# A change to a kernel

A Trainium2 kernel in raw Bass. Each change is traced through the code before it is run; then its result is given, and at the end why.

## The inputs

From the reference program:

~~~python
kernel_name = 'mk_adaln_ffn_d2_seqx_r8_3f1e5d'
~~~

The reference program's inputs, by name, type and shape:

~~~text
x: float32 [64, 32, 512]
itok_B_78_3631: int32 [64]
itok_B_2_6: int32 [64]
L0_cond_log_dt: float32 [32]
L0_cond_C: float32 [32, 64, 2]
L0_cond_log_A_real: float32 [32, 64]
L0_cond_A_imag: float32 [32, 64]
L0_cond_D: float32 [32]
L0_ffn_w1: float32 [1792, 512]
L0_ffn_w1_scale: float32 [14, 4]
L0_ffn_w3: float32 [1792, 512]
L0_ffn_w3_scale: float32 [14, 4]
L0_ffn_w2: float32 [512, 1792]
L0_ffn_w2_scale: float32 [4, 14]
L1_cond_W_gate: float32 [1376, 512]
L1_cond_W_up: float32 [1376, 512]
L1_cond_W_down: float32 [512, 1376]
L1_cond_A_gate: float32 [1, 16, 16, 512]
L1_cond_B_gate: float32 [1, 16, 1376, 16]
L1_cond_A_up: float32 [1, 16, 16, 512]
L1_cond_B_up: float32 [1, 16, 1376, 16]
L1_cond_A_down: float32 [1, 16, 16, 1376]
L1_cond_B_down: float32 [1, 16, 512, 16]
L1_ffn_W: float32 [512, 512]
L1_ffn_b: float32 [512]
~~~

## The kernel

This version passes the check below. Parts that the changes do not touch are left out, as marked.

~~~python
from contextlib import ExitStack
import numpy as np
import concourse.bass as bass
from concourse import mybir
F32 = mybir.dt.float32
F32R = mybir.dt.float32r
BF16 = mybir.dt.bfloat16
I32 = mybir.dt.int32
ALU = mybir.AluOpType
ACT = mybir.ActivationFunctionType
AX = mybir.AxisListType
P = 128
BATCH, HEADS, L = 64, 32, 512
TOK = BATCH * HEADS
KB = L // P
NT = 4
# ... lines 17 to 21 left out
NC0 = NF0 // 2
NC1 = -(-NF1 // 2)
EXP, RANK = 16, 16
GB = P // RANK
NG = BATCH // GB
NSUB = TOK // P
GT = GB * HEADS
# ... lines 29 to 44 left out
def build(nc, x_t, par, d_row, length, idx, w0, sc0, w1, tab_a, tab_l, tab_bd, wq, bias, rowbase, out):
    with ExitStack() as top:
        scope = [top]
        def sb(name, shape, dt=F32):
            return scope[0].enter_context(nc.sbuf_tensor(name, shape, dt))
        def sem(name):
            return top.enter_context(nc.semaphore(name))
        krev = [nc.dram_tensor(n, (HEADS, KROW), F32, kind="Internal").ap() for n in ("krev_hi", "krev_lo")]
        ps_gu = [top.enter_context(nc.psum_tensor(f"ps_gu{i}", [P, 512], F32))[:] for i in range(3)]
        ps_d = top.enter_context(nc.psum_tensor("ps_d", [P, 4, 512], F32))
        ps_t = top.enter_context(nc.psum_tensor("ps_t", [P, 512], F32))
        G_BANK, U_BANK = (0, 2), (1, 0)
# ... lines 57 to 74 left out
        dn_hi = sb("dn_hi", [P, 2, L], F32R)
# ... lines 76 to 80 left out
        raw = sb("raw", [P, 2, 3, L])
        with ExitStack() as state_space:
# ... lines 83 to 91 left out
            kint = sb("kint", [P, 9 * HEADS], I32)
# ... lines 93 to 95 left out
        h_hi = sb("h_hi", [P, 2, TT], F32R)
        h_lo = sb("h_lo", [P, 2, TT], F32R)
        lmask = sb("lmask", [P, GT])
# ... lines 99 to 104 stand in the diff
        wsum = sb("wsum", [P, 1])
        wm = sb("wm", [P, 1])
        w_inv = sb("w_inv", [P, 1])
# ... lines 108 to 111 left out
        s_chain = sem("s_chain")
# ... lines 113 to 117 left out
        def mm3(pe, out_ap, st_hi, st_lo, mv_hi, mv_lo, start, stop, skip=False):
            pe.matmul(out_ap, st_hi, mv_hi, start=start, stop=False, skip_group_check=skip)
            pe.matmul(out_ap, st_hi, mv_lo, start=False, stop=False, skip_group_check=skip)
            return pe.matmul(out_ap, st_lo, mv_hi, start=False, stop=stop, skip_group_check=skip)
        s_par, s_drow, s_len, s_ix, s_rb, s_id = (sem(n) for n in ("s_par", "s_drow", "s_len", "s_ix", "s_rb", "s_id"))
        s_par2, s_kf, s_th, s_tl = (sem(n) for n in ("s_par2", "s_kf", "s_th", "s_tl"))
        r_row, r_next = sem("r_row"), sem("r_next")
        s_x = [sem(f"s_x{t}") for t in range(NT)]
        s_T = [sem(f"s_T{q}") for q in range(4)]
        s_sc0, s_xh, s_xl = sem("s_sc0"), sem("s_xh"), sem("s_xl")
        s_grid, s_sin, s_theta, s_trig, s_sf, s_kp, s_kh, s_kl, s_kz = (sem(n) for n in (
            "s_grid", "s_sin", "s_theta", "s_trig", "s_sf", "s_kp", "s_kh", "s_kl", "s_kz"))
        s_kw = [sem(f"s_kw{t}") for t in range(NT)]
        s_step, s_pw, s_mag, s_plink, s_den = (sem(n) for n in ("s_step", "s_pw", "s_mag", "s_plink", "s_den"))
        s_raw0, s_wsc, s_whg, s_wlg, s_whd, s_wld = ([sem(f"{n}{f}") for f in range(2)] for n in (
            "s_raw0_", "s_wsc", "s_whg", "s_wlg", "s_whd", "s_wld"))
        s_conv, s_cmul, s_yhi, s_ylo = sem("s_conv"), sem("s_cmul"), sem("s_yhi"), sem("s_ylo")
        s_g, s_u, s_silu, s_mul, s_hh, s_hl, s_d = ([sem(f"{n}{f}") for f in range(2)] for n in (
            "s_g", "s_u", "s_silu", "s_mul", "s_hh", "s_hl", "s_d"))
        s_ev, s_evk, s_x1h, s_x1l = sem("s_ev"), sem("s_evk"), sem("s_x1h"), sem("s_x1l")
        s_wall, s_wsum, e_zx = sem("s_wall"), sem("s_wsum"), sem("e_zx")
# ... lines 139 to 144 stand in the diff
        q_td, q_tev = sem("q_td"), sem("q_tev")
        e_b, e_cc, e_qm, e_wp, e_wm, e_wq, e_ss, e_am, e_rt, e_cl, e_qb, e_tp, e_qt = (sem(n) for n in (
            "e_b", "e_cc", "e_qm", "e_wp", "e_wm", "e_wq", "e_ss", "e_am", "e_rt", "e_cl", "e_qb", "e_tp", "e_qt"))
        e_w = [sem(f"e_w{i}") for i in range(2)]
        e_zf, e_xs, e_xt, e_y, e_yb, e_gb, e_op, e_od, e_out = (sem(n) for n in (
            "e_zf", "e_xs", "e_xt", "e_y", "e_yb", "e_gb", "e_op", "e_od", "e_out"))
        ss, am, ra, cc, dq = (sb(n, [P, NSUB]) for n in ("ss", "am", "ra", "cc", "dq"))
        with ExitStack() as layer0:
# ... lines 153 to 179 left out
            with ExitStack() as tables:
# ... lines 181 to 184 left out
                S = sb("S", [P, 2, HPT, NA])
# ... lines 186 to 206 left out
        lr_raw = sb("lr_raw", [P, 2, 6 * P])
        junk = sb("junk", [P, 2, L], BF16)
        b_hi = sb("b_hi", [P, 2, 2, 2 * P], F32R)
        ad_hi = sb("ad_hi", [P, 2, 2 * P], F32R)
        ad_lo = sb("ad_lo", [P, 2, 2 * P], F32R)
        b_lo = sb("b_lo", [P, 2, 2, 2 * P], F32R)
        td = sb("td", [P, TOK])
        CL = NC0 + NC1 - 1
        M1, ML = NC0 * NT, CL * NT
# ... lines 216 to 218 left out
        bd_raw, bd_lo = raw[:, 1, 0:2], raw_r[:, 1, 0:2]
        bd_hi = t_hi[:, :, 0:TT]
        bias_sb = raw[:, 1, 2]
        w_q = raw[:, 0, 0:2].rearrange("p a n -> p (a n)").bitcast(BF16).rearrange("p (k n) -> p k n", n=L)
        w_blk = [raw[:, i, 2] for i in range(2)]
        def q_t(t):
            return token_b[:, 2 * (t % 2):2 * (t % 2) + 2, 2 * TT * (2 + t // 2):2 * TT * (3 + t // 2)]
        def y_bank(s):
            return ps_gu[0] if s >= 4 and s % 2 else ps_gu[2]
        def y_row(s):
            return td[:, Y_SLOT[s] * TT:(Y_SLOT[s] + 1) * TT]
        def q_bank(t, j):
            if t >= 2:
# ... lines 232 to 238 stand in the diff
        def x_tile(a, t):
            return a[:, :, t * TT:(t + 1) * TT]
        def x_group(a, g):
            return a[:, :, g * GT:(g + 1) * GT]
# ... lines 243 to 252 left out
        def gather(pool, dst, table, group):
            return pool.indirect_dma_start(out=dst, out_offset=None, in_=table,
                                           in_offset=bass.IndirectOffsetOnAxis(ap=group, axis=0))
        with nc.Block() as block:
            @block.sync
            def _(sp):
# ... lines 259 to 266 left out
                for f in range(2):
                    sp.dma_start(raw[:, f].rearrange("p a n -> p (a n)"), w0[f]).then_inc(s_raw0[f], 16)
# ... lines 269 to 299 left out
                def weights(c):
                    for f in range(2):
                        sp.wait_ge(s_wlg[f], c)
                        sp.wait_ge(s_wld[f], c)
                        sp.dma_start(raw[:, f].rearrange("p a n -> p (a n)"),
                                     w0[bass.ds(c * 2 + f, 1)].rearrange("a p n -> p (a n)")).then_inc(s_raw0[f], 16)
                weights(1)
                sp.dma_start(rowb[:], rowbase).then_inc(s_rb, 16)
                with nc.allow_non_contiguous_dma(reason="512 small integers"):
                    for b in range(GB):
                        sp.dma_start(ixr[b * RANK:(b + 1) * RANK, :],
                                     bass.AP(tensor=idx.tensor, offset=b, ap=[[0, RANK], [GB, NG]])).then_inc(s_ix, 16)
# ... lines 312 to 315 left out
                sp.dma_start(w_all[:], wq.rearrange("p k n -> p (k n)")).then_inc(s_wall, 16)
                with sp.Fori(2, NC0) as c:
                    weights(c)
# ... lines 319 to 337 stand in the diff
                    sp.dma_start(w_blk[k % 2], wq[:, k]).then_inc(e_w[k % 2], 16)
                sp.wait_ge(e_wq, KB)
                sp.dma_start(bias_sb, bass.AP(tensor=bias.tensor, offset=0, ap=[[0, P], [1, L]])).then_inc(e_b, 16)
# ... lines 341 to 345 left out
            def _(pool):
# ... lines 347 to 387 left out
                pool.tensor_scalar(den, den, 0.5, 0.0, ALU.mult, ALU.add).then_inc(s_den, 1)
# ... lines 389 to 394 left out
                pool.affine_select(out=lm, in_=lm, compare_op=ALU.is_ge, fill=0.0, base=0,
                                   pattern=[[-RANK, GB], [0, HEADS]], channel_multiplier=1).then_inc(s_grid, 1)
                pool.wait_ge(s_grid, 5)
                pool.affine_select(out=lm, in_=lm, compare_op=ALU.is_ge, fill=0.0, base=RANK - 1,
                                   pattern=[[RANK, GB], [0, HEADS]], channel_multiplier=-1).then_inc(s_grid, 1)
                pool.memset(ident_f[:], 0.0).then_inc(s_id, 1)
                pool.wait_ge(s_id, 1)
                pool.affine_select(out=ident_f[:], in_=ident_f[:], compare_op=ALU.not_equal, fill=1.0, base=0,
# ... lines 403 to 406 left out
                pool.wait_ge(s_rb, 16)
                pool.tensor_scalar(ixr[:], ixr[:], float(RANK), 0.0, ALU.mult, ALU.add).then_inc(r_row, 1)
                pool.wait_ge(r_row, 1)
# ... lines 410 to 415 stand in the diff
                        pool.wait_ge(c_tr[g % 2], g // 2)
                    gather(pool, ar_raw[:, g % 2], tab_a, rows0[:, g:g + 1]).then_inc(c_a[g % 2], 16)
                def step(t):
                    for g in range(2):
                        gather(pool, lr_raw[:, g], tab_l, rows[:, 2 * t + g:2 * t + g + 1]).then_inc(r_l, 16)
                def lora_down_rows(t):
                    for g in range(2):
# ... lines 423 to 436 stand in the diff
                    pool.wait_ge(r_bl, c * NT + (NT - M1))
                    pool.wait_ge(r_lt, c * NT + (NT - M1))
                    pool.sem_inc(r_turn, 1)
                    step(0)
                def whole(t):
                    for s in range(4 * t, 4 * t + 4):
                        if s in ON_VECTOR:
                            continue
# ... lines 445 to 452 stand in the diff
                        pool.wait_ge(r_bl, RL + t + 1)
                        pool.wait_ge(r_lt, RL + t + 1)
                        step(t + 1)
# ... lines 456 to 463 left out
            def _(pe):
                def state_sums(t):
                    pe.wait_ge(s_sf, 3 * (t + 1))
                    pe.matmul(pk[:, t], onehot[:], dm[:, t % 2], start=True, stop=True)
                    for h in range(HPT):
                        last = pe.matmul(pk[:, t, h, :], S[:, t % 2, h, :], Fm[:, t % 2, h, :], start=False, stop=True,
                                         skip_group_check=True)
                    last.then_inc(s_kp, 1)
# ... lines 472 to 476 left out
                def conv(t):
                    pe.wait_ge(s_xl, t + 1)
                    for q in range(4):
# ... lines 480 to 493 left out
                        for i in range(2):
                            hh = 2 * q + i
                            for d in range(KB):
                                lags = slice(L - P * (d + 1), L - P * d)
                                h = t * HPT + hh
                                last = mm3(pe, bank[:, i, d:KB, :], toep_hi[:, hh, lags], toep_lo[:, hh, lags],
# ... lines 500 to 502 left out
                def chunk(c, first, last_chunk):
                    for t in range(NT):
# ... lines 505 to 507 left out
                        for f in range(2):
# ... lines 509 to 512 left out
                            for k in range(KB):
                                mv = (a_hi[:, k, t * TT:(t + 1) * TT], a_lo[:, k, t * TT:(t + 1) * TT])
                                last = mm3(pe, ps_gu[G_BANK[f]], gu_hi[:, f, 0, k], gu_lo[:, f, 0, k], *mv,
# ... lines 516 to 521 left out
                            for k in range(KB):
                                mv = (a_hi[:, k, t * TT:(t + 1) * TT], a_lo[:, k, t * TT:(t + 1) * TT])
                                last = mm3(pe, ps_gu[U_BANK[f]], gu_hi[:, f, 1, k], gu_lo[:, f, 1, k], *mv,
# ... lines 525 to 530 left out
                        for f in range(2):
# ... lines 532 to 538 left out
                            for k in range(KB):
                                last = mm3(pe, ps_d[:, k], dn_hi[:, f, k * P:(k + 1) * P], dn_lo[:, f, k * P:(k + 1) * P],
                                           h_hi[:, f], h_lo[:, f], start=(f == 0), stop=(f == 1), skip=True)
                            last.then_inc(s_d[f], 1)
                def first_group(u):
# ... lines 544 to 549 left out
                    for j in range(2 * KB):
                        last = pe.transpose(first_bank[u][j // KB][:, (j % KB) * P:(j % KB + 1) * P],
# ... lines 552 to 561 left out
                def transposes(u, n):
                    pe.wait_ge(c_a[u], n * 16 + 16)
                    past(pe, c_al[u], n)
                    for j in range(2 * KB):
                        last = pe.transpose(a_bank[u][:, j * P:(j + 1) * P], ar_raw[:, u, j * P:(j + 1) * P], ident_f[:])
                    last.then_inc(c_tr[u], 1)
                def pair(i, last_pair):
                    for u in range(2):
                        first = isinstance(i, int) and i == 0
                        if first and u:
                            pe.wait_ge(s_ev, M1)
# ... lines 573 to 577 left out
                        for w in range(2):
                            for k in range(KB):
                                if w == 0 and k == 0:
                                    pe.wait_ge(s_x1l, 2 * i + (u + 1))
                                last = mm3(pe, t_bank[u][:, w], ar_hi[:, u, w * KB + k], ar_lo[:, u, w * KB + k],
                                           a_hi[:, k, at], a_lo[:, k, at], start=(k == 0), stop=(k == KB - 1), skip=True)
                        last.then_inc(c_tp[u], 1)
                pair(0, False)
                with pe.Fori(1, NG // 2 - 1) as i:
                    pair(i, False)
                pair(NG // 2 - 1, True)
                def gate_up(bank, w, f, slot, t, b_ready):
                    at = slice(t * TT, (t + 1) * TT)
                    for k in range(KB):
                        mm3(pe, bank, gu_hi[:, f, w, k], gu_lo[:, f, w, k], a_hi[:, k, at], a_lo[:, k, at],
                            start=(k == 0), stop=(k == KB - 1))
                    pe.wait_ge(r_bl, b_ready)
                    for g in range(2):
                        at = slice((2 * t + g) * GT, (2 * t + g + 1) * GT)
                        wn = slice(w * P, (w + 1) * P)
                        last = mm3(pe, bank[:, g * GT:(g + 1) * GT], b_hi[:, slot, g, wn], b_lo[:, slot, g, wn],
# ... lines 599 to 631 stand in the diff
                    pe.wait_ge(r_bdl, t + 1)
                    for s in range(4):
                        sl = slice(s * P, (s + 1) * P)
                        last = mm3(pe, ps_d[:, s], td_hi[:, sl], td_lo[:, sl], bd_hi[:, s // 2], bd_lo[:, s // 2],
# ... lines 636 to 685 stand in the diff
                    for s in range(4 * t + 2 * half, 4 * t + 2 * half + 2):
                        rows_s = slice(s * P, (s + 1) * P)
                        for a in (a_hi, a_lo):
                            for k in range(KB):
                                last = pe.matmul(ps_d[:, s % 4, k * P:(k + 1) * P], a[:, k, rows_s], ident_r[:],
                                                 start=(a is a_hi and k == 0), stop=(a is a_lo), skip_group_check=True)
                        last.then_inc(e_xt, 1)
                def quantised(t):
                    if t >= 2:
                        pe.wait_ge(q_tev, RL + NT + 1)
# ... lines 696 to 702 stand in the diff
                            pe.wait_ge(e_qt, 2 * t + j - 1)
                        for n in range(2 * KB):
                            last = pe.transpose(q_bank(t, j)[:, n * P:(n + 1) * P], qb[:, j, n * P:(n + 1) * P], ident_b[:])
                        last.then_inc(e_tp, 1)
                def product(s):
                    t = s // 4
                    pe.wait_ge(e_qt, s // 2 + 1)
                    if s == 4:
                        pe.wait_ge(s_mul[1], tiles(1, ML + NT))
# ... lines 712 to 715 left out
                    for k in range(KB):
                        at = (s % 2) * L + k * P
                        last = pe.matmul(y_bank(s), q_t(t)[:, s % 4 // 2, at:at + P], w_q[:, k],
                                         start=(k == 0), stop=(k == KB - 1))
                    last.then_inc(e_y, 1)
# ... lines 721 to 732 stand in the diff
                pe.wait_ge(s_silu[1], tiles(1, ML))
                pe.wait_ge(s_wsum, 1)
                pe.wait_ge(s_id, 5)
# ... lines 736 to 742 stand in the diff
                    if t:
                        pe.wait_ge(s_silu[1], tiles(1, m))
                    if t == 3:
                        pe.wait_ge(e_yb, 4)
# ... lines 747 to 753 stand in the diff
                    if t:
                        lora_rows(t - 1)
# ... lines 756 to 771 left out
                        x_rows(t - 1, 1)
                    if t == 2:
# ... lines 774 to 785 stand in the diff
                product(8)
                product(9)
# ... lines 788 to 794 left out
            def _(act):
# ... lines 796 to 803 left out
                def x_high(t):
                    act.wait_ge(s_x[t], 16)
                    act.activation(x_tile(a_hi, t), x_tile(acc, t), ACT.Copy).then_inc(s_xh, 1)
                def kernel_high(t):
# ... lines 808 to 810 left out
                    act.activation(k_hi[:, t % 2], pk[:, t], ACT.Copy).then_inc(s_kh, 1)
# ... lines 812 to 888 left out
                def split(u, n):
                    act.wait_ge(c_tr[u], n + 1)
                    past(act, c_tp[u], n)
                    act.activation(ar_hi[:, u].rearrange("p k n -> p (k n)"), a_bank[u], ACT.Copy).then_inc(c_ah[u], 1)
                def pair(i, last_pair):
                    for u in range(2):
                        first = isinstance(i, int) and i == 0
                        if not (last_pair and u or first and not u):
                            split(1 - u, i + u)
                        act.wait_ge(c_tm[u], i + 1)
                        act.activation(t_hi[:, :, bass.ds(i * (2 * GT) + u * GT, GT)],
                                       tm[:, u].rearrange("p (a n) -> p a n", a=2), ACT.Copy).then_inc(c_th[u], 1)
                        if not last_pair:
                            at = bass.ds(i * (2 * GT) + (2 + u) * GT, GT)
                            act.activation(a_hi[:, :, at], x1b[:, :, at], ACT.Copy).then_inc(s_x1h, 1)
# ... lines 904 to 907 left out
                def gate(f, m):
                    act.wait_ge(s_g[f], tiles(f, m) + 1)
                    act.wait_ge(s_hl[f], tiles(f, m))
                    act.activation(s_act[:, f], ps_gu[G_BANK[f]], ACT.Silu).then_inc(s_silu[f], 1)
                def hidden_high(f, m, r):
                    act.wait_ge(s_mul[f], tiles(f, m) + 1)
                    act.wait_ge(s_d[1], m)
                    act.wait_ge(q_td, r + 1)
                    act.activation(h_hi[:, f], s_act[:, f], ACT.Copy).then_inc(s_hh[f], 1)
                def down_rows(nf, r):
                    act.wait_ge(r_lt, r + 1)
                    act.wait_ge(q_td, r + 1)
# ... lines 920 to 949 stand in the diff
                        r = c * NT + (t - M1)
                        last_tile = t == NT - 1
                        for f in range(2):
                            gate(f, m)
                            hidden_high(f, m, r)
                            if f == 0:
                                down_rows(2, r)
                            if last_tile:
                                act.wait_ge(s_u[f], tiles(f, m) + 1)
                                next_gate_up(f, c)
                        act.wait_ge(s_u[1], tiles(1, m) + 1)
                        b_split(2, r + 1)
                        if last_tile:
                            act.wait_ge(s_d[1], m + 1)
                            for f in range(2):
                                act.activation(dn_hi[:, f], raw[:, f, 2], ACT.Copy).then_inc(s_whd[f], 1)
                def bd_split(t):
                    act.wait_ge(r_bd, (t + 1) * 32)
                    act.wait_ge(s_u[1], tiles(1, ML) + 1)
                    if t:
                        act.wait_ge(q_bd, t)
                    act.activation(bd_hi, bd_raw, ACT.Copy).then_inc(r_bdh, 1)
                def td_high(t):
                    act.wait_ge(r_tdm, t + 1)
                    act.wait_ge(s_u[1], tiles(1, ML) + 1)
                    if t:
                        act.wait_ge(q_bd, t)
                    act.activation(td_hi, td[:, t * TT:(t + 1) * TT], ACT.Copy).then_inc(r_tdh, 1)
# ... lines 978 to 1069 left out
            def _(dve):
# ... lines 1071 to 1213 left out
                def chunk(c, first, last_chunk):
                    for t in range(NT):
# ... lines 1216 to 1240 left out
                        if last_chunk and t == NT - 1:
                            for u in range(2):
                                dve.wait_ge(c_ah[u], 1)
                                for w in range(2):
                                    sl = slice(w * KB, (w + 1) * KB)
# ... lines 1246 to 1251 left out
                        if last_chunk and t == NT - 1:
                            for b, n in ((0, GB), (GB, GB), (2 * GB, BATCH - 2 * GB)):
                                sl = slice(b, b + n)
# ... lines 1255 to 1313 left out
                def pair(i, last_pair):
                    for u in range(2):
                        first = isinstance(i, int) and i == 0
# ... lines 1317 to 1326 left out
                        if not last_pair:
                            ahead = bass.ds(i * (2 * GT) + (2 + u) * GT, GT)
                            dve.wait_ge(s_x1h, 2 * i + (u + 3))
                            dve.tensor_tensor(a_lo[:, :, ahead], x1b[:, :, ahead], a_hi[:, :, ahead].bitcast(F32),
                                              ALU.subtract).then_inc(s_x1l, 1)
# ... lines 1332 to 1339 left out
                def up(f, m):
                    dve.wait_ge(s_u[f], tiles(f, m) + 1)
                    dve.wait_ge(s_silu[f], tiles(f, m) + 1)
                    dve.tensor_tensor(s_act[:, f], s_act[:, f], ps_gu[U_BANK[f]], ALU.mult).then_inc(s_mul[f], 1)
                def hidden_low(f, m):
                    dve.wait_ge(s_hh[f], tiles(f, m) + 1)
                    dve.tensor_tensor(h_lo[:, f], s_act[:, f], h_hi[:, f].bitcast(F32), ALU.subtract).then_inc(s_hl[f], 1)
                def down_rows(nf, r):
                    dve.wait_ge(r_adh, r + 1)
                    dve.tensor_tensor(ad_lo[:, 0:nf].rearrange("p f n -> p (f n)"), ps_t[:, 0:2 * P * nf],
                                      ad_hi[:, 0:nf].rearrange("p f n -> p (f n)").bitcast(F32), ALU.subtract).then_inc(r_adl, 1)
                def td_add(t, r):
                    dve.wait_ge(q_td, r + 2)
                    ts = td[:, t * TT:(t + 1) * TT]
                    dve.tensor_tensor(ts, ts, ps_t[:], ALU.add).then_inc(q_tev, 1)
                def b_split(nf, before):
                    for f in range(nf):
                        dve.wait_ge(r_bh, before + f + 1)
# ... lines 1358 to 1386 stand in the diff
                        r = c * NT + (t - M1)
                        last_tile = t == NT - 1
                        for f in range(2):
                            up(f, m)
                            hidden_low(f, m)
                            if f == 0:
                                down_rows(2, r)
                            if last_tile:
                                next_gate_up(f, c)
                        b_split(2, c * (2 * NT) + (2 * (t - M1) + 2 - NT))
                        dve.wait_ge(s_d[1], m + 1)
                        zt = z[:, 4 * t:4 * t + 4]
                        dve.tensor_tensor(zt, zt, ps_d[:], ALU.add).then_inc(s_ev, 1)
# ... lines 1400 to 1403 left out
                def bd_split(t):
                    dve.wait_ge(r_bdh, t + 1)
                    dve.tensor_tensor(bd_lo, bd_raw, bd_hi.bitcast(F32), ALU.subtract).then_inc(r_bdl, 1)
# ... lines 1407 to 1538 left out
def kernel(**inputs):
# ... lines 1540 to 1542 left out
    def stack2(v):
        return np.concatenate([v, v], axis=0)
    def padded(v, axis, n):
        shape = list(v.shape)
        shape[axis] = n
        w = np.zeros(shape, v.dtype)
        w[tuple(slice(0, k) for k in v.shape)] = v
        return w
    def by_block(w, rows_reversed):
        w = w.reshape(-1, P, KB, P)
        if rows_reversed:
            w = w[..., ::-1]
        return w.transpose(0, 3, 2, 1).reshape(-1, P, KB * P)
# ... lines 1556 to 1562 stand in the diff
                                a["L0_cond_log_A_real"].T, a["L0_cond_A_imag"].T,
                                a["L0_cond_C"][..., 0].T, a["L0_cond_C"][..., 1].T], axis=1)),
        "d_row": a["L0_cond_D"][None, :],
        "length": a["itok_B_78_3631"],
        "idx": a["itok_B_2_6"],
        "w0": slots(a["L0_ffn_w1"], a["L0_ffn_w3"], a["L0_ffn_w2"], True),
        "sc0": np.concatenate([a["L0_ffn_w1_scale"], a["L0_ffn_w3_scale"], a["L0_ffn_w2_scale"].T], axis=1),
        "w1": slots(padded(a["L1_cond_W_gate"], 0, 2 * NC1 * P), padded(a["L1_cond_W_up"], 0, 2 * NC1 * P),
                    padded(a["L1_cond_W_down"], 1, 2 * NC1 * P), False)[half_first],
        "tab_a": np.stack([a["L1_cond_A_gate"][0], a["L1_cond_A_up"][0]], axis=2).reshape(EXP * RANK, 2 * L),
        "tab_l": np.concatenate([
            padded(np.stack([a["L1_cond_B_gate"][0], a["L1_cond_B_up"][0]], axis=1), 2, 2 * NC1 * P)
            .reshape(EXP, 2, 2 * NC1, P, RANK)[:, :, half_first].reshape(EXP, 2, NC1, 2, P, RANK).transpose(2, 0, 5, 3, 1, 4).reshape(NC1, EXP, RANK, 4 * P),
            padded(a["L1_cond_A_down"][0], 2, 2 * NC1 * P)
            .reshape(EXP, RANK, 2 * NC1, P)[:, :, half_first].reshape(EXP, RANK, NC1, 2 * P).transpose(2, 0, 1, 3)], axis=3).reshape(NC1 * EXP * RANK, 6 * P),
        "tab_bd": a["L1_cond_B_down"][0].transpose(0, 2, 1).reshape(EXP * RANK, L),
        "wq": a["L1_ffn_W"].T.reshape(KB, P, L).transpose(1, 0, 2),
# ... lines 1580 to 1585 stand in the diff
        v = np.ascontiguousarray(v)
        arrays["in_" + name] = v
        args.append(nc.dram_tensor("in_" + name, v.shape, mybir.dt.from_np(v.dtype), kind="ExternalInput").ap())
# ... lines 1589 to 1592 left out
~~~

## The check

Each version is built for the chip and then run in the instruction-level simulator with its race detector on. The run must end, and the outputs must be finite and agree with the reference within bounds. A version can fail by a data race, a semaphore race, a deadlock, NaN or inf, wrong values, a read of memory that it has not written, or a refusal by the build. The simulator fills memory that was never written with NaN and refuses most reads of bytes that still belong to an earlier tile.

## Change 1, to the kernel above

~~~diff
--- before.py
+++ after.py
@@ -99,6 +99,7 @@
         ident_f = sb("ident_f", [P, P])
         rows0 = sb("rows0", [P, NG], I32)
         rows = sb("rows", [P, NG], I32)
+        rows_h = sb("rows_h", [P, NG], I32)
         ident_b = sb("ident_b", [P, P], BF16)
         ident_r = sb("ident_r", [P, P], F32R)
         ones = sb("ones", [P, P])
@@ -139,6 +140,7 @@
         c_a, c_tr, c_ah, c_al, c_tp, c_tm, c_th, c_tl = ([sem(f"{n}{i}") for i in range(2)] for n in (
             "c_a", "c_tr", "c_ah", "c_al", "c_tp", "c_tm", "c_th", "c_tl"))
         r_l, r_lt, r_turn = sem("r_l"), sem("r_lt"), sem("r_turn")
+        r_lh = [sem(f"r_lh{i}") for i in range(2)]
         r_bh, r_bl, r_bl0, r_adh, r_adl = sem("r_bh"), sem("r_bl"), sem("r_bl0"), sem("r_adh"), sem("r_adl")
         r_tdm, r_tdh, r_tdl = sem("r_tdm"), sem("r_tdh"), sem("r_tdl")
         r_bd, r_bdh, r_bdl, q_bd = sem("r_bd"), sem("r_bdh"), sem("r_bdl"), sem("q_bd")
@@ -232,7 +234,9 @@
                 return (ps_gu[1], ps_t[:])[j].bitcast(BF16)
             return (ps_gu[2], ps_gu[1])[j].bitcast(BF16)
         def tiles(f, m):
-            return m - NT if f else m
+            return m if f else m - NT
+        def half_rows(t):
+            return lr_raw[:, :, t % 2 * 3 * P:t % 2 * 3 * P + 3 * P]
         def v_sub(t, i):
             return v_f[:, i] if t >= 2 else zf[:, i]
         o_rows = out.rearrange("b h n -> (b h) n")
@@ -319,19 +323,19 @@
                 for f in range(2):
                     sp.wait_ge(s_wlg[f], NC0)
                     sp.wait_ge(s_wld[f], NC0)
-                    sp.dma_start(raw[:, f].rearrange("p a n -> p (a n)"), w1[3 * f]).then_inc(s_raw0[f], 16)
-                sp.wait_ge(s_wlg[0], NC0 + 1)
-                sp.wait_ge(s_wld[0], NC0 + 1)
-                sp.dma_start(raw[:, 0].rearrange("p a n -> p (a n)"), w1[2]).then_inc(s_raw0[0], 16)
+                    sp.dma_start(raw[:, f].rearrange("p a n -> p (a n)"), w1[2 - f]).then_inc(s_raw0[f], 16)
+                sp.wait_ge(s_wlg[1], NC0 + 1)
+                sp.wait_ge(s_wld[1], NC0 + 1)
+                sp.dma_start(raw[:, 1].rearrange("p a n -> p (a n)"), w1[3]).then_inc(s_raw0[1], 16)
                 with sp.Fori(NC0 + 1, CL) as c:
                     for f in range(2):
-                        sp.wait_ge(s_wlg[f], c + (1 - f))
-                        sp.wait_ge(s_wld[f], c + (1 - f))
+                        sp.wait_ge(s_wlg[f], c + f)
+                        sp.wait_ge(s_wld[f], c + f)
                         sp.dma_start(raw[:, f].rearrange("p a n -> p (a n)"),
                                      w1[bass.ds(c * 2 + (2 + f - 2 * NC0), 1)].rearrange("a p n -> p (a n)")).then_inc(s_raw0[f], 16)
                 for f in range(2):
-                    sp.wait_ge(s_wlg[f], CL + 1 - f)
-                    sp.wait_ge(s_wld[f], CL + 1 - f)
+                    sp.wait_ge(s_wlg[f], CL + f)
+                    sp.wait_ge(s_wld[f], CL + f)
                 for k in range(KB):
                     if k >= 2:
                         sp.wait_ge(e_wq, k - 1)
@@ -410,6 +414,8 @@
                 pool.tensor_tensor(rows0[:], ixr[:], rowb[:], ALU.add).then_inc(r_row, 1)
                 pool.tensor_tensor(rows[:], ixr[:], rowb[:], ALU.add).then_inc(r_row, 1)
                 pool.wait_ge(r_row, 3)
+                pool.tensor_scalar(rows_h[:], rows0[:], 2.0, 0.0, ALU.mult, ALU.add).then_inc(r_row, 1)
+                pool.wait_ge(r_row, 4)
                 pool.wait_ge(s_d[1], M1 - NT)
                 for g in range(NG):
                     if g >= 2:
@@ -423,14 +429,25 @@
                         gather(pool, bd_raw[:, g], tab_bd, rows0[:, 2 * t + g:2 * t + g + 1]).then_inc(r_bd, 16)
                 for i in range(2):
                     pool.wait_ge(c_tr[i], NG // 2)
+                for t in range(NT):
+                    if t >= 2:
+                        pool.wait_ge(r_bl, t - 1)
+                        pool.wait_ge(r_lt, t - 1)
+                    for g in range(2):
+                        gather(pool, half_rows(t)[:, g], tab_l.rearrange("r (h n) -> (r h) n", h=2),
+                               rows_h[:, 2 * t + g:2 * t + g + 1]).then_inc(r_lh[t % 2], 16)
+                pool.tensor_scalar(rows[:], rows[:], float(EXP * RANK), 0.0, ALU.add, ALU.add).then_inc(r_next, 1)
+                pool.wait_ge(r_next, 1)
+                pool.wait_ge(r_bl, NT)
+                pool.wait_ge(r_lt, NT)
                 step(0)
-                with pool.Fori(NC0, CL) as c:
+                with pool.Fori(NC0 + 1, CL) as c:
                     for t in range(1, NT):
                         pool.wait_ge(r_bl, c * NT + (t - M1))
                         pool.wait_ge(r_lt, c * NT + (t - M1))
                         pool.sem_inc(r_turn, 1)
                         step(t)
-                    pool.wait_ge(r_l, c * (32 * NT) + 32 * (NT - M1))
+                    pool.wait_ge(r_l, c * (32 * NT) - 32 * M1)
                     pool.sem_inc(r_turn, 1)
                     pool.tensor_scalar(rows[:], rows[:], float(EXP * RANK), 0.0, ALU.add, ALU.add).then_inc(r_next, 1)
                     pool.wait_ge(r_next, c + (1 - NC0))
@@ -445,8 +462,8 @@
                         pool.wait_ge(e_gb, s + 1)
                         pool.wait_ge(e_zx, 2 * t + 1 + s % 4 // 2)
                         pool.tensor_tensor(z[:, s], z[:, s], y_row(s), ALU.add).then_inc(e_op, 1)
-                pool.wait_ge(s_wlg[1], CL)
-                pool.wait_ge(s_wld[1], CL)
+                pool.wait_ge(s_wlg[1], CL + 1)
+                pool.wait_ge(s_wld[1], CL + 1)
                 lora_down_rows(0)
                 for t in range(NT):
                     if t + 1 < NT:
@@ -599,33 +616,33 @@
                                    t_hi[:, w, at], t_lo[:, w, at], start=False, stop=True, skip=True)
                     return last
                 def transposes(bank, nf, r):
-                    pe.wait_ge(r_l, r * 32 + 32)
+                    pe.wait_ge(r_l, r * 32 + (32 - 32 * NT))
                     for f in range(nf):
                         for g in range(2):
                             last = pe.transpose(bank[:, (2 * f + g) * P:(2 * f + g + 1) * P],
                                                 lr_raw[:, g, (4 + f) * P:(5 + f) * P], ident_f[:])
                     last.then_inc(r_lt, 1)
-                def down_part(f, c, t, m):
+                def down_part(f, c, t, m, first):
                     if t == 0:
-                        pe.wait_ge(s_wld[f], c + (1 - f))
+                        pe.wait_ge(s_wld[f], c + f)
                     pe.wait_ge(s_hl[f], tiles(f, m) + 1)
                     for s in range(4):
                         if f == 0 and isinstance(m, int) and m > ML:
                             pe.wait_ge(e_zx, 2 * (m - ML) - 1 + s // 2)
-                        elif f == 0 and s == 0:
+                        elif first and s == 0:
                             pe.wait_ge(s_ev, m)
                         sl = slice(s * P, (s + 1) * P)
                         last = mm3(pe, ps_d[:, s], h_hi[:, f, sl], h_lo[:, f, sl], dn_hi[:, f], dn_lo[:, f],
-                                   start=(f == 0), stop=(f == 1), skip=True)
+                                   start=first, stop=(f == 1), skip=True)
                     return last
-                def lora_hidden(slots, m):
-                    for f in slots:
+                def lora_hidden(blocks, m):
+                    for f, slot in blocks:
                         pe.wait_ge(s_hl[f], tiles(f, m) + 1)
                         for g in range(2):
                             sl = slice(g * P, (g + 1) * P)
-                            last = mm3(pe, ps_t[:, g * GT:(g + 1) * GT], ad_hi[:, f, sl], ad_lo[:, f, sl],
+                            last = mm3(pe, ps_t[:, g * GT:(g + 1) * GT], ad_hi[:, slot, sl], ad_lo[:, slot, sl],
                                        h_hi[:, f, g * GT:(g + 1) * GT], h_lo[:, f, g * GT:(g + 1) * GT],
-                                       start=(f == 0 and g == 0), stop=(f == slots[-1]), skip=True)
+                                       start=((f, slot) == blocks[0] and g == 0), stop=(f == 1), skip=True)
                     last.then_inc(q_td, 1)
                 def lora_rows(t):
                     pe.wait_ge(r_tdl, t + 1)
@@ -636,50 +653,53 @@
                                    start=False, stop=True, skip=True)
                     last.then_inc(q_bd, 1)
                 def half_gate(t):
-                    pe.wait_ge(s_silu[0], M1 + t)
-                    gate_up(ps_gu[0], 0, 0, 0, t, t + 1).then_inc(s_g[0], 1)
+                    pe.wait_ge(s_silu[1], M1 + t)
+                    gate_up(ps_gu[2], 0, 1, t % 2, t, t + 1).then_inc(s_g[1], 1)
                 def half_up(t):
-                    pe.wait_ge(s_mul[0], M1 + t)
-                    gate_up(ps_gu[1], 1, 0, 0, t, t + 1).then_inc(s_u[0], 1)
+                    pe.wait_ge(s_mul[1], M1 + t)
+                    gate_up(ps_gu[0], 1, 1, t % 2, t, t + 1).then_inc(s_u[1], 1)
                     pe.wait_ge(q_tev, t + 1)
-                    transposes(ps_t, 1, t)
-                pe.wait_ge(c_tm[0], NG // 2)
+                    pe.wait_ge(r_lh[t % 2], t // 2 * 32 + 32)
+                    for g in range(2):
+                        last = pe.transpose(ps_t[:, g * P:(g + 1) * P], half_rows(t)[:, g, 2 * P:3 * P], ident_f[:])
+                    last.then_inc(r_lt, 1)
+                for u in range(2):
+                    pe.wait_ge(c_tm[u], NG // 2)
                 pe.sem_inc(q_td, 1)
                 pe.sem_inc(q_tev, 1)
-                pe.wait_ge(s_wlg[0], NC0 + 1)
-                pe.wait_ge(s_mul[1], M1)
+                pe.wait_ge(s_wlg[1], NC0 + 1)
+                pe.wait_ge(s_silu[0], M1)
                 half_gate(0)
                 half_up(0)
                 for t in range(NT):
                     if t + 1 < NT:
                         half_gate(t + 1)
-                    down_part(0, NC0, t, M1 + t).then_inc(s_d[1], 1)
+                    down_part(1, NC0, t, M1 + t, True).then_inc(s_d[1], 1)
                     pe.wait_ge(r_adl, t + 1)
-                    lora_hidden((0,), M1 + t)
+                    lora_hidden(((1, t % 2),), M1 + t)
                     if t + 1 < NT:
                         half_up(t + 1)
-                pe.wait_ge(s_silu[0], M1 + NT)
                 with pe.Fori(NC0 + 1, CL) as c:
                     for t in range(NT):
                         m = c * NT + t
                         r = c * NT + (t - M1)
                         for f in range(2):
                             if t == 0:
-                                pe.wait_ge(s_wlg[f], c + (1 - f))
+                                pe.wait_ge(s_wlg[f], c + f)
                             pe.wait_ge((s_mul, s_silu)[f][1], tiles(1, m))
                             gate_up(ps_gu[G_BANK[f]], 0, f, f, t, r + 1).then_inc(s_g[f], 1)
                             if f:
-                                pe.wait_ge(s_silu[0], m + 1)
+                                pe.wait_ge(s_silu[0], tiles(0, m) + 1)
                             else:
-                                pe.wait_ge(s_mul[0], m)
+                                pe.wait_ge(s_mul[0], tiles(0, m))
                             gate_up(ps_gu[U_BANK[f]], 1, f, f, t, r + 1).then_inc(s_u[f], 1)
                             if f == 0:
                                 pe.wait_ge(q_tev, r + 1)
                                 transposes(ps_t, 2, r)
-                        down_part(0, c, t, m)
-                        down_part(1, c, t, m).then_inc(s_d[1], 1)
+                        down_part(0, c, t, m, True)
+                        down_part(1, c, t, m, False).then_inc(s_d[1], 1)
                         pe.wait_ge(r_adl, r + 1)
-                        lora_hidden((0, 1), m)
+                        lora_hidden(((0, 0), (1, 1)), m)
                 def x_rows(t, half):
                     pe.wait_ge(s_id, 6)
                     pe.wait_ge(e_zf, t + 1)
@@ -696,7 +716,7 @@
                     else:
                         pe.wait_ge(s_silu[1], tiles(1, ML + t + 2) + 1)
                         pe.wait_ge(e_yb, 4 * t)
-                        pe.wait_ge(s_mul[0], ML + t + 3)
+                        pe.wait_ge(s_mul[0], tiles(0, ML + t + 3))
                     for j in range(2):
                         pe.wait_ge(e_qb, 4 * t + 2 * j + 2)
                         if t == 3:
@@ -721,12 +741,12 @@
                 def gate_0(t):
                     m = ML + t
                     if t == 0:
-                        pe.wait_ge(s_wlg[0], CL + 1)
+                        pe.wait_ge(s_wlg[0], CL)
                     pe.wait_ge(s_mul[1], tiles(1, m))
                     gate_up(ps_gu[0], 0, 0, 0, t, RL + t + 1).then_inc(s_g[0], 1)
                 def up_0(t):
                     m = ML + t
-                    pe.wait_ge(s_mul[0], m)
+                    pe.wait_ge(s_mul[0], tiles(0, m))
                     if t == 3:
                         pe.wait_ge(e_qt, 2)
                     gate_up(ps_gu[1], 1, 0, 0, t, RL + t + 1).then_inc(s_u[0], 1)
@@ -736,7 +756,7 @@
                 pe.matmul(ps_gu[2][:, 0:1], ones[:], wsum[:], start=True, stop=True).then_inc(e_wp, 1)
                 gate_0(0)
                 up_0(0)
-                pe.wait_ge(s_wlg[1], CL)
+                pe.wait_ge(s_wlg[1], CL + 1)
                 pe.wait_ge(e_wm, 1)
                 for t in range(NT):
                     m = ML + t
@@ -747,7 +767,7 @@
                     gate_up(ps_gu[2], 0, 1, 1, t, RL + t + 1).then_inc(s_g[1], 1)
                     pe.wait_ge(q_tev, RL + t + 1)
                     transposes(ps_t, 2, RL + t)
-                    pe.wait_ge(s_silu[0], m + 1)
+                    pe.wait_ge(s_silu[0], tiles(0, m) + 1)
                     gate_up(ps_gu[0], 1, 1, 1, t, RL + t + 1).then_inc(s_u[1], 1)
                     if t >= 2:
                         quantised(t - 2)
@@ -774,12 +794,12 @@
                         product(4 * t - 6)
                     if t == 3:
                         product(4 * t - 5)
-                    down_part(0, CL, t, m)
+                    down_part(0, CL, t, m, True)
                     if t == 2:
                         product(4 * t - 5)
-                    down_part(1, CL, t, m).then_inc(s_d[1], 1)
+                    down_part(1, CL, t, m, False).then_inc(s_d[1], 1)
                     pe.wait_ge(r_adl, RL + t + 1)
-                    lora_hidden((0, 1), m)
+                    lora_hidden(((0, 0), (1, 1)), m)
                 lora_rows(3)
                 quantised(2)
                 x_rows(3, 0)
@@ -920,30 +940,39 @@
                     act.activation(ad_hi[:, 0:nf].rearrange("p f n -> p (f n)"), ps_t[:, 0:2 * P * nf],
                                    ACT.Copy).then_inc(r_adh, 1)
                 def b_split(nf, r):
-                    act.wait_ge(r_l, r * 32 + 32)
+                    act.wait_ge(r_l, r * 32 + (32 - 32 * NT))
                     for f in range(nf):
                         act.activation(b_hi[:, f], b_rows(f), ACT.Copy).then_inc(r_bh, 1)
                 def next_gate_up(f, c):
-                    act.wait_ge(s_raw0[f], c * 16 + (32 - 16 * f))
+                    act.wait_ge(s_raw0[f], c * 16 + (16 + 16 * f))
                     act.activation(gu_hi[:, f].rearrange("p a k n -> p (a k n)"), lanes(raw[:, f]),
                                    ACT.Copy).then_inc(s_whg[f], 1)
                 act.wait_ge(s_id, 2)
                 act.activation(ident_r[:], ident_f[:], ACT.Copy).then_inc(s_id, 1)
                 act.wait_ge(c_tp[0], NG // 2)
-                b_split(1, 0)
-                gate(0, M1)
+                def half_b_split(t):
+                    act.wait_ge(r_lh[t % 2], t // 2 * 32 + 32)
+                    act.activation(b_hi[:, t % 2], half_rows(t)[:, :, 0:2 * P], ACT.Copy).then_inc(r_bh, 1)
+                half_b_split(0)
+                act.wait_ge(c_tp[1], NG // 2)
+                half_b_split(1)
+                gate(1, M1)
                 for t in range(NT):
                     m = M1 + t
-                    hidden_high(0, m, t)
-                    down_rows(1, t)
-                    act.wait_ge(s_u[0], m + 1)
-                    b_split(1 if t + 1 < NT else 2, t + 1)
+                    hidden_high(1, m, t)
+                    act.wait_ge(r_lt, t + 1)
+                    act.wait_ge(q_td, t + 1)
+                    act.activation(ad_hi[:, t % 2], ps_t[:, 0:2 * P], ACT.Copy).then_inc(r_adh, 1)
+                    act.wait_ge(s_u[1], m + 1)
+                    if t + 2 < NT:
+                        half_b_split(t + 2)
                     if t + 1 < NT:
-                        gate(0, m + 1)
+                        gate(1, m + 1)
                     else:
-                        next_gate_up(0, NC0)
+                        next_gate_up(1, NC0)
+                        b_split(2, NT)
                         act.wait_ge(s_d[1], m + 1)
-                        act.activation(dn_hi[:, 0], raw[:, 0, 2], ACT.Copy).then_inc(s_whd[0], 1)
+                        act.activation(dn_hi[:, 1], raw[:, 1, 2], ACT.Copy).then_inc(s_whd[1], 1)
                 with act.Fori(NC0 + 1, CL) as c:
                     for t in range(NT):
                         m = c * NT + t
@@ -1358,29 +1387,38 @@
                         ins = dve.tensor_tensor(b_lo[:, f], b_rows(f), b_hi[:, f].bitcast(F32), ALU.subtract)
                         ins.then_inc(r_bl if f == nf - 1 else r_bl0, 1)
                 def next_gate_up(f, c):
-                    dve.wait_ge(s_whg[f], c + (2 - f))
+                    dve.wait_ge(s_whg[f], c + (1 + f))
                     dve.tensor_tensor(gu_lo[:, f].rearrange("p a k n -> p (a k n)"), lanes(raw[:, f]),
                                       gu_hi[:, f].rearrange("p a k n -> p (a k n)").bitcast(F32),
                                       ALU.subtract).then_inc(s_wlg[f], 1)
                 def next_down(f, c):
-                    dve.wait_ge(s_whd[f], c + (2 - f))
+                    dve.wait_ge(s_whd[f], c + (1 + f))
                     dve.tensor_tensor(dn_lo[:, f], raw[:, f, 2], dn_hi[:, f].bitcast(F32),
                                       ALU.subtract).then_inc(s_wld[f], 1)
-                b_split(1, 0)
+                def half_b_split(t):
+                    dve.wait_ge(r_bh, t + 1)
+                    dve.tensor_tensor(b_lo[:, t % 2], half_rows(t)[:, :, 0:2 * P], b_hi[:, t % 2].bitcast(F32),
+                                      ALU.subtract).then_inc(r_bl, 1)
+                half_b_split(0)
+                half_b_split(1)
                 for t in range(NT):
                     m = M1 + t
-                    up(0, m)
-                    hidden_low(0, m)
-                    down_rows(1, t)
-                    b_split(1 if t + 1 < NT else 2, t + 1)
-                    if t + 1 == NT:
-                        next_gate_up(0, NC0)
+                    up(1, m)
+                    hidden_low(1, m)
+                    dve.wait_ge(r_adh, t + 1)
+                    dve.tensor_tensor(ad_lo[:, t % 2], ps_t[:, 0:2 * P], ad_hi[:, t % 2].bitcast(F32),
+                                      ALU.subtract).then_inc(r_adl, 1)
+                    if t + 2 < NT:
+                        half_b_split(t + 2)
+                    elif t + 1 == NT:
+                        next_gate_up(1, NC0)
+                        b_split(2, NT)
                     dve.wait_ge(s_d[1], m + 1)
                     dve.tensor_copy(z[:, 4 * t:4 * t + 4], ps_d[:]).then_inc(s_ev, 1)
                     dve.wait_ge(q_td, t + 2)
                     dve.tensor_copy(td[:, t * TT:(t + 1) * TT], ps_t[:]).then_inc(q_tev, 1)
                     if t + 1 == NT:
-                        next_down(0, NC0)
+                        next_down(1, NC0)
                 with dve.Fori(NC0 + 1, CL) as c:
                     for t in range(NT):
                         m = c * NT + t
@@ -1556,7 +1594,7 @@
     def slots(gate, up, down, rows_reversed):
         return np.stack([by_block(gate, rows_reversed), by_block(up, rows_reversed),
                          down.reshape(L, -1, P).transpose(1, 2, 0)], axis=2).reshape(-1, P, 3 * L)
-    half_first = [0, 2 * NC1 - 1] + list(range(1, 2 * NC1 - 1))
+    half_first = [2 * NC1 - 1] + list(range(2 * NC1 - 1))
     lay = {
         "x_t": a["x"].transpose(2, 1, 0).reshape(KB, P, TOK).transpose(1, 0, 2),
         "par": stack2(np.stack([np.broadcast_to(a["L0_cond_log_dt"][None, :], (NSTATE, HEADS)),
@@ -1580,6 +1618,8 @@
         "bias": a["L1_ffn_b"][None, :],
         "rowbase": np.repeat((np.arange(P)[:, None] % RANK).astype(np.int32), NG, axis=1),
     }
+    tab_l = lay["tab_l"].reshape(NC1, EXP * RANK, 6, P)
+    lay["tab_l"] = np.concatenate([tab_l[:1][:, :, [2, 3, 5, 0, 1, 4]], tab_l[1:]]).reshape(NC1 * EXP * RANK, 6 * P)
     nc = bacc.Bacc("TRN2", target_bir_lowering=False, num_devices=1, dynamic_dma_scratch_size=8192)
     arrays, args = {}, []
     for name, v in lay.items():
~~~

### Trace

1. Hunks in order.
   - `rows_h` is added ([P, NG] I32), and so is the pair `r_lh`.
   - `tiles` now lags slot 0 instead of slot 1. `half_rows(t)` names half of `lr_raw`.
   - Sync loads `w1[2 - f]`, then `w1[3]`, with waits `c + f`.
   - Pool forms `rows_h`, gathers four half rows, advances `rows`, and starts its loop at NC0+1.
   - PE runs the half chunk on slot 1 (banks 2 and 0) with `b`/`ad` slots `t % 2`. `down_part` and `lora_hidden` take new arguments.
   - ACT and DVE get `half_b_split` and use `ad[:, t % 2]`.
   - The host reorders `half_first` and the first chunk of `tab_l`.

2. Host layout. `half_first` becomes [pad, 0, 1, ...], so chunk 0 has padding in slot 0 and block 0 in slot 1. `w1[1]` is that block, `w1[2]` and `w1[3]` are chunk 1, and the loop index at c=NC0+1 is 4+f, chunk 2. The `tab_l` blocks are f0w0, f0w1, f1w0, f1w1, A0, A1. Permutation [2,3,5,0,1,4] puts slot 1's gate, up and A_down in the first 3P. Skipping the other half drops only the padded block.

3. Gather indices. The view "(r h) n" with h=2 makes half 0 of row r row 2r, and `rows_h` is 2.0 times `rows0`. The largest is 510, in bounds. `rows0` is complete at `r_row` 3, and `pool.wait_ge(r_row, 4)` orders `rows_h` before the gathers. The destination `half_rows(t)[:, g]` is [P, 384], matching the table row.

4. Can a gather overwrite a half still being read? Trips 0 and 1 use separate halves, after both `c_tr` waits. Trip 2 waits `r_bl` 1 and `r_lt` 1. The first says DVE has read tile 0, and DVE waited on ACT's `r_bh`; the second says the PE transposes are done. Trip 3 waits for 2 and 2. `step(0)`, which writes whole rows, waits for NT and NT. `r_lh[0]` goes to 64 only after the ACT and PE waits at 32 have passed, so no wait has ambiguous increments.

5. `r_l` no longer counts the half chunk. For r=NT the wait is 4*32+32-128 = 32, which is `step(0)`. Pool at c=NC0+1 waits 128(c-NC0) = 128, four steps, before changing `rows`. The first `rows` addition has no reader in flight, since the half gathers use `rows_h`. `r_next` is 1 there and 2 on the first loop trip, equal to `c + (1 - NC0)`.

6. Weight counts. Slot 1: NC0 conversions, then `w1[1]` gives NC0+1 and `w1[3]` NC0+2. `next_gate_up(1, NC0)` waits 16*NC0+32, the load of `w1[3]`. Slot 0 at c=NC0+1 waits 16*(NC0+2), the load of `w1[4]`. The final counts are CL for slot 0 and CL+1 for slot 1, matching the Sync waits, `gate_0`, Pool's wait before `bd_raw`, and `s_wld[f], c + f`. The first conversion of slot 1 stands in unprinted lines. The old half phase did not contain it and the old loop needed it at c=NC0+1, so it lies earlier in ACT and DVE order.

7. PSUM banks in the half chunk. Gate writes bank 2 after `s_silu[1]` M1+t; up writes bank 0 after `s_mul[1]` M1+t. Bank 0 was also slot 0's gate in layer 0, covered by `pe.wait_ge(s_silu[0], M1)`. Both `c_tm` waits release the pair banks. ACT and DVE read `G_BANK[1]`=2 and `U_BANK[1]`=0, as written. Does the removed `s_silu[0]` wait expose bank 0 on loop entry? The first gate waits `s_mul[1]` at `tiles(1, m)` = M1+NT, the last half-chunk reader. Bank 1 waits `s_mul[0]` at M1, and it was not used in the half chunk. The up of slot 1 waits `s_silu[0]` M1+1.

8. `b` slots. ACT writes slot 0 again for tile 2 after `s_u[1]` M1+1, when PE has finished gate and up of tile 0. Tile 3 follows M1+2. `b_split(2, NT)` follows M1+4, so both slots are free. DVE follows through `r_bh` 3, 4, 5, 6, which equal `t + 1` and `before + f + 1`; the loop's formula then starts at NT+2, matching. Whether `b_hi` overlays pair buffers is left out; slot 0 follows `c_tp[0]` and slot 1 follows `c_tp[1]` too.

9. `ad` and `ps_t`. The ACT write to `ad_hi[:, t % 2]` waits `q_td` t+1, beyond the previous hidden product. `ad_lo` follows `r_adh`, PE follows `r_adl`, and `half_up(t+1)` waits `q_tev` t+2, DVE's copy. Thus no two engines meet in that bank. In `lora_hidden` one start at g=0 clears the bank's bits and g=1 overwrites disjoint columns, which the Trainium skill's PSUM page allows. In the two-block call only (0, 0) starts.

10. `down_part`: the half chunk has `first` true with f=1, so it waits `s_ev` M1+t and starts each `ps_d` bank. The full chunk starts with f=0 and adds f=1. `s_d[1]` still rises once a tile. In the last chunk the `e_zx` arm still belongs to f=0.

11. Deadlock trial. Tile 0: ACT splits tiles 0 and 1 from ungated gathers. PE does gate(0), up(0), and gives `r_lt` 1, so gather 2 goes. DVE's split of tile 2 then needs ACT's, which needs only `s_u[1]` M1+1 and that gather. DVE next copies `z` and `td`, giving `q_tev` 2. PE's up(1) and transposes follow and give `r_lt` 2 for gather 3. Tile 2: gate(3) wants `r_bl` 4, given by DVE in tile 1; up(3) wants `q_tev` 4, the copy of tile 2. Tile 3: `r_lt` 4 frees `step(0)` and `b_split(2, NT)` gets `r_l` 32. ACT and DVE run `next_gate_up` and `b_split` in the same order. No cycle appears.

12. Old weights: `gu_hi[:, 1]` is replaced after `s_u[1]` M1+4, and `dn_hi[:, 1]` after `s_d[1]` M1+4. `dn_lo` follows `s_whd[1]` NC0+2. No early overwrite remains.

13. Space and operands. `rows_h` adds 32 bytes of data; the total cannot be formed. The new ACT and DVE operands are fp32 or float32r SBUF or PSUM views of [P, 2, 256] or [P, 256], and Pool touches no PSUM.

14. Weighing: counts, banks and layouts agree on first, middle and last trips. The riskiest new access is the gather of tile 2 into the half holding tile 0, closed by `pool.wait_ge(r_bl, t - 1)` with `pool.wait_ge(r_lt, t - 1)`. What remains is unprinted code that might still count slot 0 by plain m. The forecast is a pass.

Verdict before the run: it passes the check (chance of passing: 82 in 100).

### Result

The version passed the check. It also gave the right result on a Trainium2 chip.

## Why change 1 passed

A near version failed with a semaphore race:

~~~text
SemaphoreRace: Activation (I-4484) waits for semaphore $195 r_l >= 32, which can be met by Pool (I-427) (incremented it to 16), Pool (I-430) (incremented it to 32) and also by Pool (I-433) (incremented it to 48), Pool (I-436) (incremented it to 64): on hardware the wait may pass after either.
~~~

From that version to this one:

~~~diff
--- before.py
+++ after.py
@@ -141,4 +141,5 @@
             "c_a", "c_tr", "c_ah", "c_al", "c_tp", "c_tm", "c_th", "c_tl"))
         r_l, r_lt, r_turn = sem("r_l"), sem("r_lt"), sem("r_turn")
+        r_lh = [sem(f"r_lh{i}") for i in range(2)]
         r_bh, r_bl, r_bl0, r_adh, r_adl = sem("r_bh"), sem("r_bl"), sem("r_bl0"), sem("r_adh"), sem("r_adl")
         r_tdm, r_tdh, r_tdl = sem("r_tdm"), sem("r_tdh"), sem("r_tdl")
@@ -435,6 +436,5 @@
                     for g in range(2):
                         gather(pool, half_rows(t)[:, g], tab_l.rearrange("r (h n) -> (r h) n", h=2),
-                               rows_h[:, 2 * t + g:2 * t + g + 1]).then_inc(r_l, 16)
-                pool.wait_ge(r_l, 32 * NT)
+                               rows_h[:, 2 * t + g:2 * t + g + 1]).then_inc(r_lh[t % 2], 16)
                 pool.tensor_scalar(rows[:], rows[:], float(EXP * RANK), 0.0, ALU.add, ALU.add).then_inc(r_next, 1)
                 pool.wait_ge(r_next, 1)
@@ -448,5 +448,5 @@
                         pool.sem_inc(r_turn, 1)
                         step(t)
-                    pool.wait_ge(r_l, c * (32 * NT) + 32 * (NT - M1))
+                    pool.wait_ge(r_l, c * (32 * NT) - 32 * M1)
                     pool.sem_inc(r_turn, 1)
                     pool.tensor_scalar(rows[:], rows[:], float(EXP * RANK), 0.0, ALU.add, ALU.add).then_inc(r_next, 1)
@@ -617,5 +617,5 @@
                     return last
                 def transposes(bank, nf, r):
-                    pe.wait_ge(r_l, r * 32 + 32)
+                    pe.wait_ge(r_l, r * 32 + (32 - 32 * NT))
                     for f in range(nf):
                         for g in range(2):
@@ -660,5 +660,5 @@
                     gate_up(ps_gu[0], 1, 1, t % 2, t, t + 1).then_inc(s_u[1], 1)
                     pe.wait_ge(q_tev, t + 1)
-                    pe.wait_ge(r_l, t * 32 + 32)
+                    pe.wait_ge(r_lh[t % 2], t // 2 * 32 + 32)
                     for g in range(2):
                         last = pe.transpose(ps_t[:, g * P:(g + 1) * P], half_rows(t)[:, g, 2 * P:3 * P], ident_f[:])
@@ -941,5 +941,5 @@
                                    ACT.Copy).then_inc(r_adh, 1)
                 def b_split(nf, r):
-                    act.wait_ge(r_l, r * 32 + 32)
+                    act.wait_ge(r_l, r * 32 + (32 - 32 * NT))
                     for f in range(nf):
                         act.activation(b_hi[:, f], b_rows(f), ACT.Copy).then_inc(r_bh, 1)
@@ -952,5 +952,5 @@
                 act.wait_ge(c_tp[0], NG // 2)
                 def half_b_split(t):
-                    act.wait_ge(r_l, t * 32 + 32)
+                    act.wait_ge(r_lh[t % 2], t // 2 * 32 + 32)
                     act.activation(b_hi[:, t % 2], half_rows(t)[:, :, 0:2 * P], ACT.Copy).then_inc(r_bh, 1)
                 half_b_split(0)
~~~

The easiest break was the half-row gathers' completion count. Tiles 0 and 1 are gathered with no wait between them, since only `if t >= 2:` adds waits.

The near version put every half-row gather on `r_l`. Its message shows ACT's wait for 32 being met by Pool I-427 and I-430, or also by I-433 and I-436, counting to 64. That wait is likely `act.wait_ge(r_l, t * 32 + 32)` at t = 0, with the second pair being tile 1. The DMA page gives the rule: two DMAs in flight on one semaphore can fill the count before the first has landed. The message applies it.

Here `.then_inc(r_lh[t % 2], 16)` gives tiles 0 and 1 a semaphore each. Tile 2 returns to `r_lh[0]` only after `pool.wait_ge(r_bl, t - 1)` and `pool.wait_ge(r_lt, t - 1)`, both at 1. The first implies ACT's wait for 32 has passed, through `r_bh`; the second implies PE's has. Tile 3 does the same at 2 on `r_lh[1]`. The same two waits keep the half of `lr_raw` from being overwritten early.

`r_l` now starts with `step(0)`, so `r * 32 + (32 - 32 * NT)` gives 32 at r = NT. Pool's loop wait gives 128 at c = NC0 + 1, which is four steps.

The trace in hindsight. Step 4 decided it: it ran the gathers of tiles 0 to 3 and found that `r_lh[0]` reaches 64 only after both waits at 32 have passed. Step 5 recounted the shifted `r_l` waits, 32 and 128, correctly. It did not spell out that tiles 0 and 1 in flight together are why two semaphores are needed. Steps 6, 7 and 8 rested partly on left-out lines: the first conversion of slot 1, the pair phase's banks, and a possible overlay of `b_hi`. The pass, in the simulator and on the chip, shows no failure there.

To carry over. When gathers are issued ahead into two buffers with no wait between them and a reader waits for one buffer while the other may be in flight, check that each buffer has its own semaphore and that its next increment follows either every reader's wait on the previous count or the increments which that wait counted. Then recount every wait on the old semaphore, which has lost those increments.
